# A change to a kernel

A Trainium2 kernel in raw Bass. Each change is traced through the code before it is run; then its result is given, and at the end why.

## The inputs

From the reference program:

~~~python
kernel_name = 'mk_flamingo_gated_d2_seqx_r2_a54e1a'
~~~

The reference program's inputs, by name, type and shape:

~~~text
x: float32 [8, 224, 512]
ctx_1024: float32 [8, 750, 512]
mask_BxSxS2_bf1: bool [8, 224, 750]
g_xattn: float32 [2]
g_ffn: float32 [2]
L0_xattn_Wq: float32 [512, 512]
L0_xattn_Wk: float32 [512, 512]
L0_xattn_Wv: float32 [512, 512]
L0_xattn_Wo: float32 [512, 512]
L0_ffn_w1: float32 [2048, 512]
L0_ffn_conv_w: float32 [2048, 1, 3]
L0_ffn_conv_b: float32 [2048]
L0_ffn_w2: float32 [512, 2048]
L1_xattn_Wq: float32 [512, 512]
L1_xattn_Wkv: float32 [512, 1024]
L1_xattn_Wo: float32 [512, 512]
L1_ffn_w_gate: float32 [1408, 512]
L1_ffn_w_up: float32 [1408, 512]
L1_ffn_w_down: float32 [512, 1408]
~~~

## The kernel

This version passes the check below. Parts that the changes do not touch are left out, as marked.

~~~python
from contextlib import ExitStack
import concourse.bass as bass
from concourse import mybir
F32 = mybir.dt.float32
BF16 = mybir.dt.bfloat16
I32 = mybir.dt.int32
U8 = mybir.dt.uint8
ALU = mybir.AluOpType
ACT = mybir.ActivationFunctionType
AX = mybir.AxisListType
P = 128
B, S, D, M = 8, 224, 512, 750
HALF = S // 2
KC = D // P
# ... lines 15 to 17 left out
EPS = 1e-5
MASKED = 2.0 ** 100
SPLIT_TERMS = ((0, 0), (0, 1), (1, 0))
class Chain:
    def __init__(self, eng, sem):
        self.eng, self.sem, self.base, self.k = eng, sem, 0, 0
    def link(self, ins):
        ins.then_inc(self.sem, 1)
        self.k += 1
        self.eng.wait_ge(self.sem, self.base + self.k)
    def enter_loop(self, i, per_turn):
        self.before = self.base + self.k
        self.per_turn = per_turn
        self.base, self.k = i * per_turn + self.before, 0
    def leave_loop(self, turns):
        assert self.k == self.per_turn, ("links in a turn", self.k)
        self.base, self.k = self.before + turns * self.per_turn, 0
def inverse_root(link, v, y, t):
    nc_v = link.nc.vector
    link(nc_v.tensor_scalar(v, v, EPS, None, ALU.add))
    link(nc_v.tensor_scalar(t.bitcast(I32), v.bitcast(I32), 1, None, ALU.logical_shift_right))
    link(nc_v.tensor_scalar(y.bitcast(I32), t.bitcast(I32), -1.0, float(0x5F3759DF), ALU.mult, ALU.add))
    for _ in range(3):
        link(nc_v.scalar_tensor_tensor(t, y, -0.5, y, ALU.mult, ALU.mult))
        link(nc_v.tensor_tensor(t, t, v, ALU.mult))
        link(nc_v.scalar_tensor_tensor(y, t, 1.5, y, ALU.add, ALU.mult))
# ... lines 44 to 49 left out
    def __init__(self, index, parity, last=None):
        self.index, self.parity, self.number = index, parity, last
# ... lines 52 to 59 left out
def cross_attention(nc, tag, x_in, x_out, ctx_t, weights, gate, masks, H):
    DK = D // H
    HC = H // KC
    G = HC // 2
    GROUPS = H // G
    VW = 2 * DK + 1
    scale = float(DK) ** -0.5
    stacked = DK == 32
    H2 = H // 2
    def quarter_units(q, b):
        kq = b + 1 if q < 3 else b + 2
        cc = (q + 1) % KC
# ... lines 72 to 84 left out
        if (b + 1).exists():
            turn = ((0, 1, 2), (3,), (4, 5), ()) if stacked else ((0, 1), (2,), (3, 4, 5), ())
# ... lines 87 to 92 left out
        use = (2, 0) if len(units) <= 2 * HC else (2, 0, 1, 3)
# ... lines 94 to 103 left out
    def prologue_steps(b):
        steps = [("X", 0, b), ("X", 1, b)]
        for cc in range(KC):
            steps += [("K", (cc, 0), b), ("K", (cc, 1), b), ("Q", cc, b)]
        for h in range(H):
            steps += [("heads", h, b)]
            steps += [("V", j, b) for j in range(NJ) if j * H // NJ == h]
            if h in (H2, H2 + 1):
                steps += [("X", h - H2, b + 1)]
            if h == H2 + 1:
                steps += [("M", 0, b)]
        return steps + [("M", 1, b), ("K", (0, 0), b + 1), ("K", (0, 1), b + 1), ("Q", 0, b + 1)]
    with ExitStack() as ctx:
        def sb(name, shape, dt):
# ... lines 118 to 125 stand in the diff
        k_tmp = sb("k_tmp", [P, 2, 2, M], BF16)
        q_tmp = sb("q_tmp", [P, 2, 2, S], BF16)
        k_st = sb("k_st", [P, 2, 16 * M], BF16)
        q_st = sb("q_st", [P, 2, 16 * S], BF16)
        v_st = sb("v_st", [P, 2, NJ, H, VW], BF16)
        p32 = sb("p32", [P, 2, NJ * S], F32)
        p_hl = sb("p_hl", [P, 2, 2, NJ * S], BF16)
        xin = sb("xin", [HALF, 2, D], F32)
        xn = sb("xn", [HALF, 2, D], F32)
        xnT = sb("xnT", [P, 2, KC, S], BF16)
        stats = sb("stats", [HALF, 2, 6], F32)
        mv = sb("mv", [HALF, 2, 2], F32)
        root = sb("root", [HALF, 7, 2], F32)
        bearer = sb("bearer", [HALF, 2], F32)
# ... lines 140 to 162 left out
        def fresh_queries(bank, k):
            t = bank.rearrange("p (c s) -> p c s", c=KC)
            return t[:, :, 0 if k == 0 else 2 * P - S:P]
        def maxima_banks(b, h, s):
            return (sm, psum[:, 0:2, :], psum[:, 2:4, :])[(2 * h + s) % 3] if b.number == 0 else sm
        w_in = [sem(f"w_in{n}") for n in range(4)]
        g_in, ctx_in, x_in_s, xres_in = sem("g_in"), sem("ctx_in"), sem("x_in"), sem("xres_in")
# ... lines 170 to 175 stand in the diff
        ctx_hi, ctx_split = sem("ctx_hi"), sem("ctx_split")
        xn_ready = sem("xn_ready")
        unit_mm, unit_hi, unit_done = sem("unit_mm"), sem("unit_hi"), sem("unit_done")
        st_ready, exp_done, phi_done, plo_done, pv_done = (
            sem("st_ready"), sem("exp_done"), sem("phi_done"), sem("plo_done"), sem("pv_done"))
        moments, roots = sem("moments"), sem("roots")
        sm_ready, sm_done, o_done = sem("sm_ready"), sem("sm_done"), sem("o_done")
# ... lines 183 to 189 stand in the diff
        class Units:
            def __init__(self, per_row=UBODY):
                self.base, self.k, self.per_row, self.start = 0, 0, per_row, 0
            def next(self):
                self.k += 1
                return self.base + self.k
            def bank(self):
                return banks[:, (self.start + self.k) % 2, :]
            def enter_loop(self, i):
                self.before = self.base + self.k
                self.base, self.k, self.start = self.before + i * (2 * self.per_row), 0, self.before
            def leave_loop(self):
                assert self.k == 2 * self.per_row, (self.k, self.per_row)
                self.base, self.k = self.before + PAIRS * 2 * self.per_row, 0
# ... lines 204 to 227 left out
        if stacked:
# ... lines 229 to 233 left out
        block = ctx.enter_context(nc.Block())
        @block.sync
        def _(sp):
            def load_weights():
                for n in range(4):
                    stage = k_st[:, n // 2, :].bitcast(F32)[:, (n % 2) * KC * D:(n % 2 + 1) * KC * D]
                    sp.dma_start(stage.rearrange("p (c n) -> p c n", c=KC),
# ... lines 241 to 246 stand in the diff
                sp.sem_inc(sp_steps, 1)
            def load_ctx(b, kh):
                at = 0 if b.number == 0 else value(b.index)
                if not (b.number == 0 and kh == 0):
                    sp.wait_ge(ctx_split, value(b.index * 2 + kh))
                    settle()
                sp.dma_start(c32[:, :, :], ctx_t[bass.ds(at, 1), :, :, kh * MK:(kh + 1) * MK].rearrange(
                    "o p c m -> p (o c) m")).then_inc(ctx_in, 16)
            def load_x(b):
                if b.number == 0:
                    at = 0
                else:
                    at = value(b.index)
                    sp.wait_ge(xn_ready, at)
# ... lines 261 to 276 left out
            def load_residual(b):
                at, sent = value(b.index), value(b.index * 32 + 1)
                sp.wait_ge(out_sent, sent)
                settle()
                sp.dma_start(xo[:, :, :], x_in[bass.ds(at, 1), :, :, :].rearrange(
                    "o s p d -> p (o s) d")).then_inc(xres_in, 16)
            def store(b, s, n_done):
                at, n_done = value(b.index), value(n_done)
                sp.wait_ge(unit_done, n_done)
# ... lines 286 to 302 stand in the diff
                    c0 = (0 if stacked else 8) + g * H2
                    dst = q_st[m_row + part:m_row + part + 1, b.parity, c0 * S:(c0 + H2) * S]
                    sp.dma_start(dst.rearrange("o (h s) -> o h s", h=H2),
                                 m_parts[:, g, part, :]).then_inc(m_in[g], 16)
            def after_unit(unit):
# ... lines 308 to 316 stand in the diff
                    store(b, k, n)
            def prologue(b):
                load_x(b + 1)
                load_ctx(b + 1, 0)
                for step in prologue_steps(b):
# ... lines 322 to 325 left out
                    if step == ("M", 1, b):
# ... lines 327 to 341 left out
            row = Item(0, 0, 0)
            load_x(row)
            load_ctx(row, 0)
            load_weights()
            load_ctx(row, 1)
            load_masks(row)
            sp.wait_ge(w_hi, 4)
# ... lines 349 to 356 stand in the diff
        def _(pool):
            chain = Chain(pool, pool_own)
            chain.link(nc.gpsimd.memset(ident[:, :], 0.0))
            nc.gpsimd.affine_select(out=ident[:, :], in_=ident[:, :], compare_op=ALU.not_equal, fill=1.0, base=0,
                                    pattern=[[-1, P]], channel_multiplier=1).then_inc(preset, 1)
            nc.gpsimd.memset(root[:, 4, :], EPS)
            nc.gpsimd.memset(root[:, 5, :], -0.5)
            chain.link(nc.gpsimd.memset(root[:, 6, :], 1.5))
            nc.gpsimd.memset(v_st[:, :, :, :, DK:DK + 1], 1.0).then_inc(preset, 1)
            def row_roots(b):
                v, y, t, half_v, eps, minus_half, three_halves = (root[:, k, :] for k in range(7))
                pool.wait_ge(moments, b.index + 1)
                if b.number != 0:
                    pool.wait_ge(xn_ready, b.index)
# ... lines 371 to 380 left out
                ins.then_inc(roots, 1)
# ... lines 382 to 393 left out
            def quarter(q, b):
                if b.exists():
                    for h in range(q * HC, (q + 1) * HC):
# ... lines 397 to 402 left out
                        nc.gpsimd.tensor_tensor(p_hl[0:MC, h % 2, 1, :], p32[0:MC, h % 2, :],
                                                p_hl[0:MC, h % 2, 0, :], ALU.subtract).then_inc(plo_done, 1)
            walk(pool.Fori, quarter, prologue, lambda i: chain.enter_loop(i, 2 * 9), lambda: chain.leave_loop(PAIRS))
        @block.scalar
        def _(act):
# ... lines 408 to 421 left out
            def mask_bias(b):
                if masks:
                    act.wait_ge(mask_in, (b.index + 1) * 16)
                    if b.number is None or b.number >= 2:
                        act.wait_ge(sm_done, (b.index - 1) * (2 * H))
                    nc.scalar.activation(mask_b[:, b.parity, :, :], mask8[:, :, :], ACT.Copy, scale=MASKED,
                                         bias=-MASKED).then_inc(mask_ready, 1)
            def mask_bias_t(b):
                if masks:
                    act.wait_ge(maskT_in, (b.index + 1) * 16)
                    if b.number is None or b.number >= 2:
                        act.wait_ge(st_ready, b.index * H)
                    nc.scalar.activation(maskT_b[:, b.parity, :, :], maskT8[:, :, :], ACT.Copy, scale=MASKED,
                                         bias=-MASKED).then_inc(mask_ready, 1)
            def unit_hi_part(unit):
                kind, k, b = unit
# ... lines 438 to 444 left out
                if kind == "K":
                    cc, kh = k
                    if b.number is None or b.number > 0 or cc >= 2:
                        moved = b.index + 1 if cc >= 2 else b.index
                        act.wait_ge(st_in[(cc - 2) % KC], moved * (N_ST_DMA * 16))
# ... lines 450 to 452 left out
                elif kind == "V":
                    if k == 0 and (b.number is None or b.number >= 2):
                        act.wait_ge(pv_done, (b.index - 1) * H)
# ... lines 456 to 467 left out
            def exponentials(b, h):
                hd = b.index * H + h
                par = h % 2
                act.wait_ge(st_ready, H + hd + 1)
# ... lines 472 to 521 left out
        def _(dve):
            own = Chain(dve, dve_own)
# ... lines 524 to 526 left out
            def split_weights():
                for n in range(4):
# ... lines 529 to 531 left out
                    nc.vector.tensor_tensor(hl[:, 1, :], stage, hl[:, 0, :], ALU.subtract).then_inc(w_lo, 1)
            def row_moments(b):
# ... lines 534 to 538 left out
                nc.vector.bn_aggr(mv[:, 1, :], stats[:, 1, :]).then_inc(moments, 1)
            def normalise(b):
                dve.wait_ge(roots, b.index + 1)
# ... lines 542 to 544 left out
                ins.then_inc(xn_ready, 1)
            def split_ctx(b, kh):
                cols = slice(kh * MK, (kh + 1) * MK)
                dve.wait_ge(ctx_hi, b.index * 2 + kh + 1)
                nc.vector.tensor_tensor(chl[:, 1, :, cols], c32[:, :, :], chl[:, 0, :, cols],
                                        ALU.subtract).then_inc(ctx_split, 1)
            def unit_lo_part(unit):
                kind, k, b = unit
# ... lines 553 to 556 left out
                if kind == "OP":
                    dve.wait_ge(unit_mm, n)
                    dve.wait_ge(xres_in, (b.index + 1) * 16)
                    nc.vector.scalar_tensor_tensor(xo[:, k, :], bank[0:HALF, :], tg[0:HALF, 0:1], xo[:, k, :],
                                                   ALU.mult, ALU.add).then_inc(unit_done, 1)
                    return
                dve.wait_ge(unit_hi, his.next())
                if kind == "K":
                    cc, kh = k
# ... lines 566 to 606 left out
            def outputs(b, g):
                dve.wait_ge(pv_done, b.index * H + (g + 1) * G)
# ... lines 609 to 613 left out
                nc.vector.tensor_tensor(dst, acc[:, :, :, 0:DK], o_rec[:, :, :].unsqueeze(3).broadcast_to(
                    [P, 2, G, DK]), ALU.mult).then_inc(o_done, 1)
# ... lines 616 to 633 left out
            def quarter(q, b):
# ... lines 635 to 637 left out
                for j in range(HC):
# ... lines 639 to 647 left out
                    if (h - 1) % G == 0:
                        row, done = (b, h - 2) if h >= 2 else (b + -1, H - 2 + h)
# ... lines 650 to 672 left out
        def _(pe):
            units = Units()
            pe.sem_inc(st_ready, H)
# ... lines 676 to 687 left out
            def unit_products(unit):
                kind, k, b = unit
# ... lines 690 to 694 left out
                if kind == "X" and k == 0:
                    pe.wait_ge(xn_ready, b.index + 1)
                if kind == "OT" and k == 0:
                    pe.wait_ge(o_done, (b.index + 1) * GROUPS)
                if kind == "M":
                    pe.wait_ge(sm_done, (b.index * H + (k + 1) * H2) * 2)
                if kind == "OP" and k == 0:
                    pe.wait_ge(unit_done, n - 1)
                elif not (isinstance(n, int) and n <= 2):
                    pe.wait_ge(unit_done, n - 2)
                if kind == "K":
                    cc, kh = k
# ... lines 707 to 728 left out
            def scores_t(b, h):
                hd = b.index * H + h
                if h % HC == 0:
                    pe.wait_ge(st_in[h // HC], (b.index + 1) * (N_ST_DMA * 16))
# ... lines 733 to 748 left out
            def scores(b, h, s):
                if h % HC == 0 and s == 0:
                    pe.wait_ge(st_in[h // HC], (b.index + 1) * (N_ST_DMA * 16))
# ... lines 752 to 764 left out
            def values(b, h):
# ... lines 766 to 768 left out
                if h % G == 0 and not (b.number == 0 and h == 0):
                    pe.wait_ge(o_done, b.index * GROUPS + h // G)
                for s in range(2):
                    c0 = (s * G + h % G) * VW
# ... lines 773 to 788 left out
            def quarter(q, b):
                slots = slots_of(q, b)
                for j in range(HC):
# ... lines 792 to 800 left out
                    if h < 2 and (b + -1).exists():
                        values(b + -1, H - 2 + h)
# ... lines 803 to 807 left out
                        scores(b + 1, h, 1)
                    for unit in slots[4 * j + 3]:
                        unit_products(unit)
# ... lines 811 to 819 stand in the diff
    NG = FC // GC
    RING = 4
    W = F * D // P
    with ExitStack() as ctx:
        def sb(name, shape, dt):
            return ctx.enter_context(nc.sbuf_tensor(f"{tag}_{name}", shape, dt))
        def pb(name, shape, dt=F32):
            return ctx.enter_context(nc.psum_tensor(f"{tag}_{name}", shape, dt))
        def sem(name):
            return ctx.enter_context(nc.semaphore(f"{tag}_{name}"))
        w32 = sb("w32", [P, 2, W], F32)
        w1q = sb("w1q", [P, KC, F], BF16)
# ... lines 832 to 843 left out
        xin = sb("xin", [HALF, 2, D], F32)
        xn = sb("xn", [HALF, 2, D], F32)
        xq = sb("xq", [HALF, 2, D], BF16)
        stats = sb("stats", [HALF, 2, 6], F32)
        mv = sb("mv", [HALF, 2, 2], F32)
        root = sb("root", [HALF, 3, 2], F32)
# ... lines 850 to 870 left out
        up = pb("up", [P, 2, 512])
# ... lines 872 to 876 left out
        w_in = [[sem(f"w_in{n}_{q}") for q in range(4)] for n in range(2)]
        small_in, x_in_s, xres_in, out_sent = sem("small_in"), sem("x_in"), sem("xres_in"), sem("out_sent")
# ... lines 879 to 881 left out
        xn_ready, xq_ready, xT_ready, xqT_ready, dB_mm, dB_ready = (
            sem("xn_ready"), sem("xq_ready"), sem("xT_ready"), sem("xqT_ready"), sem("dB_mm"), sem("dB_ready"))
# ... lines 884 to 888 left out
        h_scaled, hq_ready, down_ready, y_ready = sem("h_scaled"), sem("hq_ready"), sem("down_ready"), sem("y_ready")
        dve_own, pool_own = sem("dve_own"), sem("pool_own")
        QH = FC // 2
        def turns(engine_loop, turn, enter=None, leave=None):
            turn(0, 0)
            with engine_loop(0, (B - 2) // 2) as i:
                if enter:
                    enter(i)
                for n in range(2):
                    turn(i * 2 + (1 + n), 1 - n)
            if leave:
                leave()
            turn(B - 1, 1)
            turn(B, 0)
        def in_range(b):
            return not isinstance(b, int) or 0 <= b < B
        def quantise_weight(engine, own, n, wq, cols=slice(0, W)):
# ... lines 906 to 912 left out
        def _(sp):
            sp.dma_start(xin[:, :, :], x_in[0:1, :, :, :].rearrange("o s p d -> p (o s) d")).then_inc(x_in_s, 16)
            sp.dma_start(cw[:, :, :], conv_w).then_inc(small_in, 16)
            sp.dma_start(cb[:, :], conv_b).then_inc(small_in, 16)
            sp.dma_start(g_sb[:, :], gate.partition_broadcast(P)).then_inc(small_in, 16)
# ... lines 918 to 924 left out
            def turn(b, par):
                if in_range(b + 1):
                    sp.wait_ge(xn_ready, b + 1)
# ... lines 928 to 934 left out
                sp.dma_start(xres[:, :, :], x_in[bass.ds(b - 1, 1), :, :, :].rearrange(
                    "o s p d -> p (o s) d")).then_inc(xres_in, 16)
                for s in range(2):
                    sp.wait_ge(y_ready, (b - 1) * 2 + s + 2)
                    sp.sem_inc(sp_steps, 1)
                    sp.dma_start(x_out[bass.ds(b - 1, 1), s:s + 1, :, :].rearrange("o s p d -> p (o s d)"),
                                 xo[:, s, :]).then_inc(out_sent, 16)
            turns(sp.Fori, turn)
# ... lines 943 to 948 stand in the diff
            pool.wait_ge(preset, 2)
            nc.gpsimd.affine_select(out=ident[:, :], in_=ident[:, :], compare_op=ALU.not_equal, fill=1.0, base=0,
                                    pattern=[[-1, P]], channel_multiplier=1).then_inc(preset, 1)
# ... lines 952 to 959 left out
            def turn(b, par):
                if in_range(b - 1):
                    pool.wait_ge(sB_ready, b)
                    for q in range(2):
                        part = h[:, 1 - par, q * QH:(q + 1) * QH, :]
                        nc.gpsimd.tensor_tensor(part, part, sB[:, :].unsqueeze(1).broadcast_to([P, QH, S]),
                                                ALU.mult).then_inc(h_scaled, 1)
            turns(pool.Fori, turn)
        @block.scalar
        def _(act):
# ... lines 970 to 986 left out
            def turn(b, par):
                for g in range(NG if in_range(b) else 0):
# ... lines 989 to 992 left out
                    for c in range(GC):
                        ch = g * GC + c
                        src = conv[:, g % 2, c * S:(c + 1) * S]
# ... lines 996 to 1011 left out
        def _(dve):
            own = Chain(dve, dve_own)
# ... lines 1014 to 1024 left out
            def normalise(b):
# ... lines 1026 to 1028 left out
                ins.then_inc(xn_ready, 1)
                dve.wait_ge(xn_ready, b + 1)
                link(nc.vector.tensor_reduce(amax[:, :], xn[:, :, :], AX.X, ALU.max, apply_absolute_value=True))
                link(nc.vector.tensor_scalar(amax[:, :], amax[:, :], 1e-5, None, ALU.max))
            def quantise(b):
# ... lines 1034 to 1039 left out
                nc.vector.tensor_scalar(xq[:, :, :], xn[:, :, :], -ROUND, None, ALU.add).then_inc(xq_ready, 1)
# ... lines 1041 to 1049 left out
            for n in range(2):
# ... lines 1051 to 1055 left out
                nc.vector.tensor_reduce(w_sum[:, n:n + 1], part_sums[:, :], AX.X, ALU.add).then_inc(sums_ready, 1)
# ... lines 1057 to 1059 left out
                nc.vector.reciprocal(w_scale[:, n:n + 1], w_mean[:, n:n + 1]).then_inc(scale_ready, 1)
                if n == 0:
                    dve.wait_ge(scale_ready, 1)
                    quantise_weight(nc.vector, own, 0, w1q).then_inc(w_ready[0], 1)
# ... lines 1064 to 1068 left out
            def finish_group(b, par, g):
                dve.wait_ge(th_ready, b * NG + g + 1)
                nc.vector.scalar_tensor_tensor(h[:, par, g * GC:(g + 1) * GC, :], th[:, g % RING, :, :], 1.0,
                                               t[:, g % RING, :, :], ALU.add, ALU.mult).then_inc(h_ready, 1)
# ... lines 1073 to 1098 left out
            def round_hidden(b, par, q):
                dve.wait_ge(h_scaled, b * 2 + q + 1)
                part = slice(q * QH, (q + 1) * QH)
                nc.vector.tensor_scalar(hqT[:, part, :], h[:, par, part, :], ROUND, -ROUND, ALU.add,
                                        ALU.add).then_inc(hq_ready, 1)
            def add_residual(b):
                dve.wait_ge(xres_in, (b + 1) * 16)
                dve.wait_ge(out_sent, b * 32 + 1)
                for s in range(2):
                    dve.wait_ge(down_ready, b * 2 + s + 1)
                    nc.vector.scalar_tensor_tensor(xo[:, s, :], down[0:HALF, s, :], dq2[:, s:s + 1], xres[:, s, :],
                                                   ALU.mult, ALU.add).then_inc(y_ready, 1)
            def turn(b, par):
                if in_range(b):
                    dve.wait_ge(dB_ready, b + 1)
                for g in range(NG):
# ... lines 1115 to 1125 left out
                    if g == NG - 2 and isinstance(b, int) and b == 0:
                        quantise_weight(nc.vector, own, 1, w2q, slice(0, W // 2)).then_inc(w_ready[1], 1)
# ... lines 1128 to 1143 left out
        def _(pe):
# ... lines 1145 to 1150 left out
            def prepare(b):
                pe.wait_ge(xq_ready, b + 1)
# ... lines 1153 to 1188 left out
            def turn(b, par):
# ... lines 1190 to 1202 left out
                if in_range(b - 1):
                    pe.wait_ge(w_ready[1], 2)
                    for s in range(2):
                        for c in range(FC):
                            if s == 0 and c % QH == 0:
                                pe.wait_ge(hq_ready, (b - 1) * 2 + c // QH + 1)
# ... lines 1209 to 1218 left out
                    ins.then_inc(hmT_ready, 1)
            prepare(0)
            pe.wait_ge(w_ready[0], 1)
# ... lines 1222 to 1235 stand in the diff
    return a.rearrange("p (k j) -> p k j", j=16)
def fp4_rescale(engine, dst, t, scales):
    return engine.tensor_tensor(in_blocks(dst), in_blocks(t), scales.unsqueeze(2).broadcast_to(
        [t.shape[0], t.shape[1] // 16, 16]), ALU.mult)
def fp4_ffn(nc, tag, x_in, x_out, w_gate, w_up, w_down, gate):
    F = w_gate.shape[0]
    FC = F // P
    T = B * S // P
    GROUPS = [(0, 512), (512, 512), (1024, F - 1024)]
    TR = [(0, 4), (4, 4), (8, 3)]
    NG = len(GROUPS)
    x_in = x_in.rearrange("b s p d -> (b s p) d").rearrange("(t p) d -> t p d", p=P)
    x_out = x_out.rearrange("b s p d -> (b s p) d").rearrange("(t p) d -> t p d", p=P)
    with ExitStack() as ctx:
        def sb(name, shape, dt):
            return ctx.enter_context(nc.sbuf_tensor(f"{tag}_{name}", shape, dt))
        def pb(name, shape, dt=F32):
            return ctx.enter_context(nc.psum_tensor(f"{tag}_{name}", shape, dt))
        def sem(name):
            return ctx.enter_context(nc.semaphore(f"{tag}_{name}"))
        NW = KC * D
# ... lines 1257 to 1263 stand in the diff
        tg = sb("tg", [P, 1], F32)
        ident = sb("ident", [P, P], F32)
        xin = sb("xin", [P, D], F32)
# ... lines 1267 to 1283 stand in the diff
        gp = pb("gp", [P, NG, 512])
        up = pb("up", [P, NG, 512])
        tb = pb("tb", [P, 512])
        down = pb("down", [P, 512])
        w_banks = [tb[:, :], gp[:, 0, :], gp[:, 1, :], gp[:, 2, :]]
        w_in = [sem(f"w_in{n}") for n in range(4)]
        w_scaled, w_quant, wt_mm, wt_hi, wt_done = (
            sem("w_scaled"), sem("w_quant"), sem("wt_mm"), sem("wt_hi"), sem("wt_done"))
# ... lines 1292 to 1297 stand in the diff
        h_scaled, hq_ready = sem("h_scaled"), sem("hq_ready")
        down_ready, y_ready = sem("down_ready"), sem("y_ready")
        def piece(n):
            w, (f0, m) = (w_gate, w_up, w_down)[n // NG], TR[n % NG]
            if n < 2 * NG:
                return w[f0 * P:(f0 + m) * P, :].rearrange("(c p) n -> p c n", p=P), (m, D)
            return w[:, f0 * P:(f0 + m) * P].rearrange("(c p) n -> p c n", p=P), (KC, m * P)
        def adds_on_gpsimd(n):
            return n % 3 == 1
        def staged(n, buffers):
            c, cols = piece(n)[1]
            return buffers[:, n % buffers.shape[1], 0:c * cols]
        def weight_blocks(n):
            c, cols = piece(n)[1]
            view = staged(n, w32).rearrange("p (c n) -> p c n", c=c)
            f0, m = TR[n % NG]
            if n < 2 * NG:
                return [([view[:, f, k * P:(k + 1) * P] for f in range(m)],
                         lambda part, k=k: gu[:, n // NG, part, k, f0 * P:(f0 + m) * P]) for k in range(KC)]
            return [([view[:, k, f * P:(f + 1) * P] for k in range(KC)],
                     lambda part, f=f: wd[:, part, f0 + f, :]) for f in range(m)]
# ... lines 1319 to 1325 left out
        def turns(engine_loop, turn, enter=None, leave=None):
            turn(0, 0)
            with engine_loop(0, (T - 4) // 2) as i:
                if enter:
                    enter(i)
                for n in range(2):
                    turn(i * 2 + (1 + n), 1 - n)
            if leave:
                leave()
            for t in range(T - 3, T + 1):
                turn(t, t % 2)
        def number_known(t):
            return isinstance(t, int)
        def in_range(t):
            return not number_known(t) or 0 <= t < T
        block = ctx.enter_context(nc.Block())
        @block.sync
        def _(sp):
            for n in range(NP):
# ... lines 1345 to 1347 left out
                sp.dma_start(staged(n, w32).rearrange("p (c n) -> p c n", c=c), src).then_inc(w_in[n % 4], 16)
                if n == 0:
                    sp.dma_start(g_sb[:, :], gate.partition_broadcast(P)).then_inc(g_in, 16)
                    sp.dma_start(xin[:, :], x_in[0, :, :]).then_inc(x_in_s, 16)
            for t in (1, 2):
                sp.wait_ge(xn_ready, t)
                sp.dma_start(xin[:, :], x_in[t, :, :]).then_inc(x_in_s, 16)
            sp.sem_inc(out_sent, 1)
            def turn(t, par):
                if in_range(t + 3):
                    sp.wait_ge(xn_ready, t + 3)
# ... lines 1359 to 1361 left out
                if in_range(t - 1):
                    sp.wait_ge(out_sent, (t - 1) * 16 + 1)
                    sp.sem_inc(sp_steps, 1)
                    sp.dma_start(xo[:, :], x_in[bass.ds(t - 1, 1), :, :].rearrange(
# ... lines 1366 to 1368 left out
                    sp.dma_start(x_out[bass.ds(t - 1, 1), :, :].rearrange("o p d -> p (o d)"),
                                 xo[:, :]).then_inc(out_sent, 16)
            turns(sp.Fori, turn)
            sp.wait_ge(out_sent, T * 16 + 1)
        @block.gpsimd
        def _(pool):
            own = Chain(pool, pool_own)
            nc.gpsimd.memset(ident[:, :], 0.0).then_inc(preset, 1)
# ... lines 1377 to 1382 stand in the diff
                if adds_on_gpsimd(n):
# ... lines 1384 to 1412 stand in the diff
            nc.scalar.activation(tg[:, :], g_sb[:, :], ACT.Tanh).then_inc(gate_ready, 1)
            k = 0
            for n in range(NP):
                for src, dst in weight_blocks(n):
                    act.wait_ge(wt_mm, k + 1)
                    nc.scalar.activation(dst(0), w_banks[k % 4][:, 0:len(src) * P], ACT.Copy).then_inc(wt_hi, 1)
# ... lines 1419 to 1429 left out
            def h_hi(t, g):
                act.wait_ge(tb_mm, h_use(t + 1, g))
                f0, m = TR[g]
                nc.scalar.activation(hqT[:, 0, f0:f0 + m, :].rearrange("p c s -> p (c s)"), tb[:, 0:m * P],
                                     ACT.Copy).then_inc(tb_hi, 1)
            def turn(t, par):
# ... lines 1436 to 1446 left out
            turns(act.Fori, turn)
        @block.vector
        def _(dve):
            own = Chain(dve, dve_own)
            link = Linker(nc, own)
            def w_scale(n):
                dve.wait_ge(w_in[n % 4], (n // 4 + 1) * 16)
# ... lines 1454 to 1461 stand in the diff
                ins.then_inc(w_scaled, 1)
            def w_lo(n):
                k = blocks_before[n]
                for src, dst in weight_blocks(n):
                    dve.wait_ge(wt_hi, k + 1)
# ... lines 1467 to 1487 stand in the diff
                                        xqT[:, 0, :, :].rearrange("p c s -> p (c s)"),
                                        ALU.subtract).then_inc(tb_done, 1)
            def make_h(t, par, g):
                c0, w = GROUPS[g]
                dve.wait_ge(th_ready, t * NG + g + 1)
                dst = h[:, par, c0:c0 + w]
                nc.vector.scalar_tensor_tensor(dst, th[:, g, 0:w], 1.0, gp[:, g, 0:w], ALU.add,
# ... lines 1495 to 1506 stand in the diff
                nc.vector.tensor_tensor(hqT[:, 1, f0:f0 + m, :].rearrange("p c s -> p (c s)"), tb[:, 0:m * P],
                                        hqT[:, 0, f0:f0 + m, :].rearrange("p c s -> p (c s)"),
                                        ALU.subtract).then_inc(tb_done, 1)
# ... lines 1510 to 1522 stand in the diff
                        x_scale(t + 3)
                if in_range(t + 2):
                    x_lo(t + 2)
                if in_range(t - 1):
                    dve.wait_ge(xres_in, t * 16)
                    dve.wait_ge(down_ready, t)
                    nc.vector.scalar_tensor_tensor(xo[:, :], down[:, :], tg[:, 0:1], xo[:, :], ALU.mult,
                                                   ALU.add).then_inc(y_ready, 1)
            dve.sem_inc(y_ready, 1)
            for n in range(NP):
                w_scale(n)
# ... lines 1534 to 1545 stand in the diff
                make_h(0, 0, g)
            x_lo(1)
            turns(dve.Fori, turn, lambda i: own.enter_loop(i, 2 * FFN1_LINKS),
                  lambda: own.leave_loop((T - 4) // 2))
        @block.tensor
        def _(pe):
            pe.wait_ge(preset, 2)
            k = 0
            for n in range(NP):
                pe.wait_ge(w_quant, n + 1)
                for src, _ in weight_blocks(n):
# ... lines 1557 to 1563 left out
            def x_transpose(t):
                pe.wait_ge(xq_ready, t + 1)
# ... lines 1566 to 1570 left out
            def gate_up(t, g):
# ... lines 1572 to 1575 left out
                c0, w = GROUPS[g]
# ... lines 1577 to 1582 left out
            def h_transpose(t, par, g):
                if g == 0:
                    pe.wait_ge(hq_ready, t + 1)
                pe.wait_ge(tb_done, h_use(t + 1, g) - 1)
                f0, m = TR[g]
# ... lines 1588 to 1591 left out
            def turn(t, par):
# ... lines 1593 to 1605 left out
                                                   start=(c == 0 and j == 0), stop=(c == FC - 1 and j == 2))
                    ins.then_inc(down_ready, 1)
            x_transpose(0)
            for g in range(NG):
# ... lines 1610 to 1621 stand in the diff
def kernel(x, ctx_1024, mask_BxSxS2_bf1, g_xattn, g_ffn, L0_xattn_Wq, L0_xattn_Wk, L0_xattn_Wv, L0_xattn_Wo,
           L0_ffn_w1, L0_ffn_conv_w, L0_ffn_conv_b, L0_ffn_w2, L1_xattn_Wq, L1_xattn_Wkv, L1_xattn_Wo,
           L1_ffn_w_gate, L1_ffn_w_up, L1_ffn_w_down):
# ... lines 1625 to 1629 left out
    arrays = {
        "x": lay(np.asarray(x).reshape(B, 2, HALF, D)),
        "ctx_t": lay(np.asarray(ctx_1024).reshape(B, M, KC, P).transpose(0, 3, 2, 1)),
# ... lines 1633 to 1658 left out
~~~

## The check

Each version is built for the chip and then run in the instruction-level simulator with its race detector on. The run must end, and the outputs must be finite and agree with the reference within bounds. A version can fail by a data race, a semaphore race, a deadlock, NaN or inf, wrong values, a read of memory that it has not written, or a refusal by the build. The simulator fills memory that was never written with NaN and refuses most reads of bytes that still belong to an earlier tile. The race detector takes semaphore waits and drains, with what follows from them, as order. Queue order serves between TensorE's matmuls and transposes, except in the row-tile case below; on another engine it does not order a compute instruction's write after an earlier compute instruction's read, whatever the distance. It also counts as data races, when nothing orders them, two engines on one PSUM bank and 32-partition quadrant, reads included; two matmuls from different row tiles of one tiling mode into one bank and quadrant; and two Pool instructions in which different Q7 cores both read or both write the same 16 partitions, the cores being counted from each operand's start partition. A wait on an engine's compute instruction covers its earlier compute instructions. Most reads of SBUF or PSUM bytes last written under another tensor's name are refused, padding included.

## Change 1, to the kernel above

~~~diff
--- before.py
+++ after.py
@@ -118,8 +118,12 @@
             return ctx.enter_context(nc.sbuf_tensor(f"{tag}_{name}", shape, dt))
         def pb(name, shape):
             return ctx.enter_context(nc.psum_tensor(f"{tag}_{name}", shape, F32))
+        sems = []
         def sem(name):
-            return ctx.enter_context(nc.semaphore(f"{tag}_{name}"))
+            sems.append(nc.alloc_semaphore(f"{tag}_{name}"))
+            return sems[-1]
+        q_dram = nc.dram_tensor(f"{tag}_q", (KC, 2, P, S), BF16, kind="Internal").ap()
+        k_dram = nc.dram_tensor(f"{tag}_k", (KC, 2, P, M), BF16, kind="Internal").ap()
         w_sb = sb("w", [P, 4, 2, KC, D], BF16)
         c32 = sb("c32", [P, KC, MK], F32)
         chl = sb("chl", [P, 2, KC, M], BF16)
@@ -170,6 +174,7 @@
         st_in = [sem(f"st_in{c}") for c in range(KC)]
         m_in = [sem(f"m_in{g}") for g in range(2)]
         out_sent = sem("out_sent")
+        kq_sent = sem("kq_sent")
         sp_steps = sem("sp_steps")
         preset = sem("preset")
         w_hi, w_lo, gate_ready = sem("w_hi"), sem("w_lo"), sem("gate_ready")
@@ -183,7 +188,7 @@
         dve_own, pool_own = sem("dve_own"), sem("pool_own")
         if masks:
             mask_in, maskT_in, mask_ready = sem("mask_in"), sem("maskT_in"), sem("mask_ready")
-        N_ST_DMA = 6 * HC
+        N_ST_DMA = 6
         mid = Item(3, 1)
         UBODY = sum(len(quarter_units(q, b) + last_unit(q, b)) for q, b in ((2, mid), (3, mid), (0, mid + 1), (1, mid + 1)))
         PAIRS = (B - 2) // 2
@@ -241,6 +246,7 @@
                                  weights[n].rearrange("(c p) n -> p c n", p=P)).then_inc(w_in[n], 16)
             sp.dma_start(g_sb[:, :], gate.partition_broadcast(P)).then_inc(g_in, 16)
             units = Units()
+            n_sent = Units(KC)
             def value(v):
                 return v if isinstance(v, int) else sp.snap(v)
             def settle():
@@ -286,17 +292,25 @@
                 settle()
                 sp.dma_start(x_out[bass.ds(at, 1), s:s + 1, :, :].rearrange(
                     "o s p d -> p (o s d)"), xo[:, s, :]).then_inc(out_sent, 16)
-            def regroup(b, cc, n_done, stack, tmp, width, parts):
+            def send_k(cc, n_done):
                 sp.wait_ge(unit_done, n_done)
+                sp.dma_start(k_dram[cc].rearrange("a p m -> p a m"), k_tmp[:, cc % 2, :, :]).then_inc(kq_sent, 16)
+            def send_q_and_regroup(b, cc, n_done):
+                n_done, n_both = value(n_done), value(n_sent.next() * 32)
+                n_used = value((b.index - 1) * H + (cc + 1) * HC)
+                sp.wait_ge(unit_done, n_done)
+                sp.dma_start(q_dram[cc].rearrange("a p s -> p a s"), q_tmp[:, cc % 2, :, :]).then_inc(kq_sent, 16)
+                sp.wait_ge(kq_sent, n_both)
                 if b.number is None or b.number >= 2:
-                    n_used = value((b.index - 1) * H + (cc + 1) * HC)
                     settle()
                     sp.wait_ge(st_ready, n_used)
-                for (row, col), part in zip(((0, 0), (32, 0), (64, 0)) if stacked else ((0, 0), (64, 0), (0, 8)), parts):
-                    for h in range(HC):
-                        c0 = col + cc * HC + h
-                        sp.dma_start(stack[row:row + DK, b.parity, c0 * width:(c0 + 1) * width],
-                                     tmp[h * DK:(h + 1) * DK, cc % 2, part, :]).then_inc(st_in[cc], 16)
+                for stack, tmp, width, parts in ((k_st, k_dram, M, (0, 1, 0)), (q_st, q_dram, S, (0, 0, 1))):
+                    for (row, col), part in zip(((0, 0), (32, 0), (64, 0)) if stacked else ((0, 0), (64, 0), (0, 8)),
+                                                parts):
+                        c0 = col + cc * HC
+                        sp.dma_start(stack[row:row + DK, b.parity, c0 * width:(c0 + HC) * width].rearrange(
+                            "p (h n) -> p h n", h=HC), tmp[cc, part].rearrange(
+                            "(h p) n -> p h n", h=HC)).then_inc(st_in[cc], 16)
             def move_maxima(b, g, n_done):
                 sp.wait_ge(unit_done, n_done)
                 for part in range(3):
@@ -308,9 +322,9 @@
                 kind, k, b = unit
                 n = units.next()
                 if kind == "K" and k[1] == 1:
-                    regroup(b, k[0], value(n), k_st, k_tmp, M, (0, 1, 0))
+                    send_k(k[0], value(n))
                 elif kind == "Q":
-                    regroup(b, k, value(n), q_st, q_tmp, S, (0, 0, 1))
+                    send_q_and_regroup(b, k, n)
                 elif kind == "M":
                     move_maxima(b, k, n)
                 elif kind == "OP":
@@ -349,8 +363,10 @@
             sp.wait_ge(w_lo, 4)
             def enter(i):
                 units.enter_loop(i)
+                n_sent.enter_loop(i)
             def leave():
                 units.leave_loop()
+                n_sent.leave_loop()
             walk(sp.Fori, quarter, prologue, enter, leave)
             sp.wait_ge(out_sent, B * 2 * 16 + 1)
         @block.gpsimd
@@ -811,9 +827,10 @@
                 for unit in last_unit(q, b):
                     unit_products(unit)
             walk(pe.Fori, quarter, prologue, units.enter_loop, units.leave_loop)
+    return sems
 LINKS_PER_ROW = 44 - 14
 ROUND = 1.5 * 2.0 ** 23
-def bit_ffn(nc, tag, x_in, x_out, w1T, conv_w, conv_b, w2T, gate):
+def bit_ffn(nc, tag, x_in, x_out, w1T, conv_w, conv_b, w2T, gate, old_sems):
     F = w1T.shape[1]
     FC = F // P
     GC = 2
@@ -943,6 +960,7 @@
             sp.wait_ge(out_sent, B * 2 * 16 + 1)
         @block.gpsimd
         def _(pool):
+            nc.clear_and_free_semaphores(old_sems)
             nc.gpsimd.memset(ones[:, :], 1.0).then_inc(preset, 1)
             pool.wait_ge(preset, 1)
             nc.gpsimd.memset(ident[:, :], 0.0).then_inc(preset, 1)
@@ -1222,14 +1240,19 @@
             turns(pe.Fori, turn)
 FFN0_LINKS = 28
 STEP = 1.5 * 2.0 ** 22
-def fp4_scale(link, src, mags, scales, unscales, powers, t, floor):
+def fp4_scale(link, src, scales, small, powers, t, floor):
+    fp4_divide(link, src, scales, small, t, floor)
+    return fp4_powers(link, powers, t)
+def fp4_divide(link, src, scales, small, t, floor):
     nv = link.nc.vector
     blocks = [src.shape[0], src.shape[1] // 16, 16]
-    link(nv.tensor_reduce(mags, in_blocks(src), AX.X, ALU.max, apply_absolute_value=True))
-    link(nv.tensor_scalar(scales, mags, 1.0 / 6.0, floor, ALU.mult, ALU.max))
-    link(nv.reciprocal(unscales, scales))
-    link(nv.tensor_scalar(unscales, unscales, 1.0 - 2.0 ** -22, None, ALU.mult))
-    link(nv.tensor_tensor(in_blocks(t), in_blocks(src), unscales.unsqueeze(2).broadcast_to(blocks), ALU.mult))
+    link(nv.tensor_reduce(small, in_blocks(src), AX.X, ALU.max, apply_absolute_value=True))
+    link(nv.tensor_scalar(scales, small, 1.0 / 6.0, floor, ALU.mult, ALU.max))
+    link(nv.reciprocal(small, scales))
+    link(nv.tensor_scalar(small, small, 1.0 - 2.0 ** -22, None, ALU.mult))
+    link(nv.tensor_tensor(in_blocks(t), in_blocks(src), small.unsqueeze(2).broadcast_to(blocks), ALU.mult))
+def fp4_powers(link, powers, t):
+    nv = link.nc.vector
     link(nv.tensor_scalar(powers.bitcast(I32), t.bitcast(I32), 0x7F800000, None, ALU.bitwise_and))
     return nv.tensor_scalar(powers, powers, 1.0, STEP, ALU.max, ALU.mult)
 def in_blocks(a):
@@ -1257,7 +1280,7 @@
         w32 = sb("w32", [P, 4, NW], F32)
         wt = sb("wt", [P, 2, NW], F32)
         wp = sb("wp", [P, 2, NW], F32)
-        w_small = sb("w_small", [P, 2, 3, NW // 16], F32)
+        w_scales = sb("w_scales", [P, 2, NW // 16], F32)
         gu = sb("gu", [P, 2, 2, KC, F], BF16)
         wd = sb("wd", [P, 2, FC, D], BF16)
         g_sb = sb("g", [P, 1], F32)
@@ -1267,17 +1290,20 @@
         xn = sb("xn", [P, D], F32)
         xt = sb("xt", [P, D], F32)
         xp = sb("xp", [P, D], F32)
-        x_small = sb("x_small", [P, 3, D // 16], F32)
+        x_scales = sb("x_scales", [P, D // 16], F32)
+        x_small = sb("x_small", [P, D // 16], F32)
         xq = sb("xq", [P, D], F32)
+        bearer = sb("bearer", [P, 1], F32)
         stats = sb("stats", [P, 6], F32)
         mv = sb("mv", [P, 2], F32)
-        root = sb("root", [P, 3, 1], F32)
+        root = sb("root", [P, 7], F32)
         xqT = sb("xqT", [P, 2, KC, P], BF16)
         th = sb("th", [P, NG, 512], F32)
         h = sb("h", [P, 2, F], F32)
         ht = sb("ht", [P, F], F32)
         hp = sb("hp", [P, F], F32)
-        h_small = sb("h_small", [P, 3, F // 16], F32)
+        h_scales = sb("h_scales", [P, F // 16], F32)
+        h_small = sb("h_small", [P, F // 16], F32)
         hq = sb("hq", [P, 2, F], F32)
         hqT = sb("hqT", [P, 2, FC, P], BF16)
         xo = sb("xo", [P, D], F32)
@@ -1292,6 +1318,7 @@
         g_in, x_in_s, xres_in, out_sent = sem("g_in"), sem("x_in"), sem("xres_in"), sem("out_sent")
         sp_steps, preset, gate_ready = sem("sp_steps"), sem("preset"), sem("gate_ready")
         dve_own, pool_own = sem("dve_own"), sem("pool_own")
+        moments, roots = sem("moments"), sem("roots")
         xn_ready, x_scaled, xq_ready = sem("xn_ready"), sem("x_scaled"), sem("xq_ready")
         tb_mm, tb_hi, tb_done = sem("tb_mm"), sem("tb_hi"), sem("tb_done")
         gu_ready, th_ready, gated, h_made = sem("gu_ready"), sem("th_ready"), sem("gated"), sem("h_made")
@@ -1377,6 +1404,9 @@
             pool.wait_ge(preset, 1)
             nc.gpsimd.affine_select(out=ident[:, :], in_=ident[:, :], compare_op=ALU.not_equal, fill=1.0, base=0,
                                     pattern=[[-1, P]], channel_multiplier=1).then_inc(preset, 1)
+            nc.gpsimd.memset(root[:, 4:5], EPS)
+            nc.gpsimd.memset(root[:, 5:6], -0.5)
+            own.link(nc.gpsimd.memset(root[:, 6:7], 1.5))
             for n in range(NP):
                 pool.wait_ge(w_scaled, n + 1)
                 t, p = staged(n, wt), staged(n, wp)
@@ -1384,29 +1414,48 @@
                     own.link(nc.gpsimd.tensor_tensor(t, t, p, ALU.add))
                 own.link(nc.gpsimd.tensor_tensor(t, t, p, ALU.subtract))
                 fp4_rescale(nc.gpsimd, staged(n, w32), t,
-                            w_small[:, n % 2, 1, 0:t.shape[1] // 16]).then_inc(w_quant, 1)
+                            w_scales[:, n % 2, 0:t.shape[1] // 16]).then_inc(w_quant, 1)
+            def x_root(t):
+                v, y, r, half_v, eps, minus_half, three_halves = (root[:, k:k + 1] for k in range(7))
+                pool.wait_ge(moments, t + 1)
+                if not (number_known(t) and t == 0):
+                    pool.wait_ge(xn_ready, t)
+                own.link(nc.gpsimd.tensor_tensor(v, mv[:, 1:2], eps, ALU.add))
+                nc.gpsimd.tensor_tensor(y, v, minus_half, ALU.pow)
+                own.link(nc.gpsimd.tensor_tensor(half_v, v, minus_half, ALU.mult))
+                for n in range(2):
+                    own.link(nc.gpsimd.tensor_tensor(r, y, y, ALU.mult))
+                    own.link(nc.gpsimd.tensor_tensor(r, r, half_v, ALU.mult))
+                    own.link(nc.gpsimd.tensor_tensor(r, r, three_halves, ALU.add))
+                    ins = nc.gpsimd.tensor_tensor(y, y, r, ALU.mult)
+                    if n == 0:
+                        own.link(ins)
+                ins.then_inc(roots, 1)
             def x_round(t):
                 pool.wait_ge(x_scaled, t + 1)
                 own.link(nc.gpsimd.tensor_tensor(xt[:, :], xt[:, :], xp[:, :], ALU.add))
                 own.link(nc.gpsimd.tensor_tensor(xt[:, :], xt[:, :], xp[:, :], ALU.subtract))
                 if not (number_known(t) and t == 0):
                     pool.wait_ge(tb_mm, x_use(t - 3))
-                fp4_rescale(nc.gpsimd, xq[:, :], xt[:, :], x_small[:, 1, :]).then_inc(xq_ready, 1)
+                fp4_rescale(nc.gpsimd, xq[:, :], xt[:, :], x_scales[:, :]).then_inc(xq_ready, 1)
             def h_round(t, par):
                 pool.wait_ge(h_scaled, t + 1)
                 own.link(nc.gpsimd.tensor_tensor(ht[:, :], ht[:, :], hp[:, :], ALU.add))
                 own.link(nc.gpsimd.tensor_tensor(ht[:, :], ht[:, :], hp[:, :], ALU.subtract))
                 if not (number_known(t) and t <= 1):
                     pool.wait_ge(tb_mm, h_use(t - 1, NG - 1))
-                fp4_rescale(nc.gpsimd, hq[:, par, :], ht[:, :], h_small[:, 1, :]).then_inc(hq_ready, 1)
+                fp4_rescale(nc.gpsimd, hq[:, par, :], ht[:, :], h_scales[:, :]).then_inc(hq_ready, 1)
             def turn(t, par):
+                if in_range(t + 3):
+                    x_root(t + 3)
                 if in_range(t):
                     h_round(t, par)
                 if in_range(t + 3):
                     x_round(t + 3)
             for t in range(3):
+                x_root(t)
                 x_round(t)
-            turns(pool.Fori, turn, lambda i: own.enter_loop(i, 2 * 4), lambda: own.leave_loop((T - 4) // 2))
+            turns(pool.Fori, turn, lambda i: own.enter_loop(i, 2 * (4 + 9)), lambda: own.leave_loop((T - 4) // 2))
         @block.scalar
         def _(act):
             act.wait_ge(g_in, 16)
@@ -1454,8 +1503,8 @@
                 if n >= 2:
                     dve.wait_ge(w_quant, n - 1)
                 src, t, p = staged(n, w32), staged(n, wt), staged(n, wp)
-                m, s, u = (w_small[:, n % 2, k, 0:src.shape[1] // 16] for k in range(3))
-                ins = fp4_scale(link, src, m, s, u, p, t, 1e-12)
+                blocks = src.shape[1] // 16
+                ins = fp4_scale(link, src, w_scales[:, n % 2, 0:blocks], up[:, n % 2, 0:blocks], p, t, 1e-12)
                 if not adds_on_gpsimd(n):
                     link(ins)
                     ins = nc.vector.tensor_tensor(t, t, p, ALU.add)
@@ -1467,21 +1516,20 @@
                     nc.vector.tensor_tensor(dst(1), w_banks[k % 4][:, 0:len(src) * P], dst(0),
                                             ALU.subtract).then_inc(wt_done, 1)
                     k += 1
-            def x_normalise(t):
+            def x_moments(t):
                 dve.wait_ge(x_in_s, (t + 1) * 16)
                 link(nc.vector.bn_stats(stats[:, :], xin[:, :]))
-                nc.vector.memset(root[:, 2, :], 0.0)
-                link(nc.vector.bn_aggr(mv[:, :], stats[:, :]))
-                link(nc.vector.tensor_copy(root[:, 0, :], mv[:, 1:2]))
-                inverse_root(link, root[:, 0, :], root[:, 1, :], root[:, 2, :])
-                nc.vector.tensor_scalar(xn[:, :], xin[:, :], mv[:, 0:1], root[:, 1, :], ALU.subtract,
+                nc.vector.memset(bearer[:, :], 0.0)
+                nc.vector.bn_aggr(mv[:, :], stats[:, :]).then_inc(moments, 1)
+            def x_normalise(t):
+                dve.wait_ge(roots, t + 1)
+                nc.vector.tensor_scalar(xn[:, :], xin[:, :], mv[:, 0:1], root[:, 1:2], ALU.subtract,
                                         ALU.mult).then_inc(xn_ready, 1)
             def x_scale(t):
                 dve.wait_ge(xn_ready, t + 1)
                 if not (number_known(t) and t == 0):
                     dve.wait_ge(xq_ready, t)
-                fp4_scale(link, xn[:, :], x_small[:, 0, :], x_small[:, 1, :], x_small[:, 2, :], xp[:, :], xt[:, :],
-                          1e-12).then_inc(x_scaled, 1)
+                fp4_scale(link, xn[:, :], x_scales[:, :], x_small[:, :], xp[:, :], xt[:, :], 1e-12).then_inc(x_scaled, 1)
             def x_lo(t):
                 dve.wait_ge(tb_hi, x_use(t - 2))
                 nc.vector.tensor_tensor(xqT[:, 1, :, :].rearrange("p c s -> p (c s)"), tb[:, :],
@@ -1495,12 +1543,13 @@
                                                ALU.mult).then_inc(gated, 1)
                 dve.wait_ge(gated, t * NG + g + 1)
                 nc.vector.tensor_tensor(dst, dst, up[:, g, 0:w], ALU.mult).then_inc(h_made, 1)
-            def h_scale(t, par):
+            def h_divide(t, par):
                 dve.wait_ge(h_made, (t + 1) * NG)
                 if not (number_known(t) and t == 0):
                     dve.wait_ge(hq_ready, t)
-                fp4_scale(link, h[:, par, :], h_small[:, 0, :], h_small[:, 1, :], h_small[:, 2, :], hp[:, :],
-                          ht[:, :], 2e-12).then_inc(h_scaled, 1)
+                fp4_divide(link, h[:, par, :], h_scales[:, :], h_small[:, :], ht[:, :], 2e-12)
+            def h_powers():
+                fp4_powers(link, hp[:, :], ht[:, :]).then_inc(h_scaled, 1)
             def h_lo(t, g):
                 f0, m = TR[g]
                 dve.wait_ge(tb_hi, h_use(t + 1, g))
@@ -1510,13 +1559,17 @@
             def turn(t, par):
                 if in_range(t - 1):
                     h_lo(t - 1, 0)
+                if in_range(t + 3):
+                    x_moments(t + 3)
                 if in_range(t):
-                    h_scale(t, par)
+                    h_divide(t, par)
                 for g in range(NG):
+                    if g < NG - 1 and in_range(t - 1):
+                        h_lo(t - 1, g + 1)
+                    if g == 0 and in_range(t):
+                        h_powers()
                     if in_range(t + 1):
                         make_h(t + 1, 1 - par, g)
-                    if g < NG - 1 and in_range(t - 1):
-                        h_lo(t - 1, g + 1)
                     if g == 0 and in_range(t + 3):
                         x_normalise(t + 3)
                     if g == 1 and in_range(t + 3):
@@ -1534,12 +1587,14 @@
                 if n >= 2:
                     w_lo(n - 2)
             for t in range(2):
+                x_moments(t)
                 x_normalise(t)
                 x_scale(t)
                 w_lo(NP - 2 + t)
             dve.wait_ge(gate_ready, 1)
             link(nc.vector.tensor_scalar(tg[:, :], tg[:, :], 0.5, None, ALU.mult))
             x_lo(0)
+            x_moments(2)
             x_normalise(2)
             x_scale(2)
             for g in range(NG):
@@ -1610,12 +1665,12 @@
                 gate_up(0, g)
             x_transpose(1)
             turns(pe.Fori, turn)
-FFN1_LINKS = 27
+FFN1_LINKS = 13
 def program(nc, x, ctx_t, mask, mask_t, g_xattn, g_ffn, Wq0T, Wk0T, Wv0T, Wo0T, w1T, conv_w, conv_b, w2T,
             Wq1, Wkv1, Wo1, w_gate, w_up, w_down, out):
     x1, x2, x3 = (nc.dram_tensor(f"x{n}", (B, 2, HALF, D), F32, kind="Internal").ap() for n in (1, 2, 3))
-    cross_attention(nc, "a0", x, x1, ctx_t, (Wq0T, Wk0T, Wv0T, Wo0T), g_xattn[0:1], None, 16)
-    bit_ffn(nc, "f0", x1, x2, w1T, conv_w, conv_b, w2T, g_ffn[0:1])
+    a0_sems = cross_attention(nc, "a0", x, x1, ctx_t, (Wq0T, Wk0T, Wv0T, Wo0T), g_xattn[0:1], None, 16)
+    bit_ffn(nc, "f0", x1, x2, w1T, conv_w, conv_b, w2T, g_ffn[0:1], a0_sems)
     cross_attention(nc, "a1", x2, x3, ctx_t, (Wq1, Wkv1[:, 0:D], Wkv1[:, D:2 * D], Wo1), g_xattn[1:2],
                     (mask, mask_t), 8)
     fp4_ffn(nc, "f1", x3, out, w_gate, w_up, w_down, g_ffn[1:2])
~~~

### Trace

1. Inventory in diff order.
 - Attention: `sem` now uses `nc.alloc_semaphore` and records into `sems`; `q_dram`, `k_dram` and `kq_sent` are new.
 - `N_ST_DMA` goes from 6·HC to 6; `n_sent = Units(KC)` is new. `regroup` splits into `send_k` and `send_q_and_regroup`, through DRAM. Semaphores are returned.
 - `bit_ffn`: gpsimd clears and frees `old_sems`.
 - `fp4_scale` splits into divide and powers; its unscales now overwrite `small`.
 - `fp4_ffn`: `w_scales` replaces `w_small`, with scratch in PSUM `up`; `x_small` and `h_small` shrink; `x_scales`, `h_scales`, `bearer`, a 7-column `root`, `moments` and `roots` are new.
 - The inverse root moves to gpsimd (`x_root`); DVE gets `x_moments`, a shorter `x_normalise`, `h_divide`, `h_powers`, and `h_lo` ahead of `make_h`. `FFN1_LINKS` is 13.

2. DMA count and shapes. `send_q_and_regroup` loops over two stacks and three parts, giving 6 DMAs on `st_in[cc]`, so 96 per row, which matches `N_ST_DMA * 16`. For H=16, HC=4 and DK=32, `"(h p) n -> p h n"` of [128, 750] gives [32, 4, 750]; the target slice is rows 32 by 4·750. For H=8, HC=2 gives [64, 2, n]. Columns `col + cc*HC` onward are the same ones the per-head loop covered.

3. Can the regroup read DRAM before the send lands? Each chunk posts 16 for K and 16 for Q, and `wait_ge(kq_sent, n_sent.next()*32)` asks for both in full. The first chunk waits 32, the second 64. The prologue issues four Qs plus Q0 of row 1, so its fifth wait is 160. The loop holds two rows, 8 Qs, matching `2 * per_row` with KC=4, and the base moves by 8 per trip. The body of `quarter_units` is left out; the prologue's K, K, Q order is printed. The full-count wait is what the Trainium skill's DMA page asks for between a DMA and one that reads its result.

4. Can a later row overwrite `k_dram[cc]` while an earlier row's regroup still reads it? The ACT K unit waits `st_in[(cc - 2) % KC]`. Row b's K(2) waits for `st_in[0]` of row b; row b+1's K(0) comes later, and `unit_done` reaches SP through ACT and DVE. For cc=2, row b+1's K(0) waits `st_in[2]` at row b, before K(2). The same waits free `k_tmp` and `q_tmp`, since every regroup follows its sends' completion. DRAM and temporaries are both ordered.

5. Stack reuse: the removed K regroup also waited `st_ready`. The K part now moves inside the Q routine, after `sp.wait_ge(st_ready, n_used)`, so both parts keep that wait. For cc=3 the value is b·H, that is all of row b-2 with the initial H; `move_maxima` for row b follows it with g=1, and with g=0 follows the cc=1 wait, which covers the first H2 heads. Could this deadlock? K(2) needs Q(0)'s regroup, issued earlier by SP; no wait points back.

6. Semaphore clear. SP's final DMA wait is on `out_sent`, and the PE waits consume `st_in`; the last `kq_sent` wait is in the last Q. The helper's internals are not printed. One attention list and one FFN list together stay far below 256, the core's count, of which some are reserved.

7. PSUM scratch in `w_scale`: `up[:, n % 2, 0:blocks]`, at most 2048/16 = 128 fp32, fits a bank. Are the operands legal? The writes are fp32 from VectorE; the broadcast multiply has SBUF `src` and one PSUM input, within the PSUM page's limit of one. PE's weight transposes use `tb` and `gp`, never `up`; `gate_up(0, …)` needs x(0), transposed after the weights, with its low part from `x_lo(0)`, later on DVE. gpsimd reads only `w_scales` in SBUF. The two buffers are guarded by `dve.wait_ge(w_quant, n - 1)`. First read of `up` follows the linked reduce.

8. `x_root` links: v, half_v (2), then 3+1, then 3, total 9. With `h_round` 2 and `x_round` 2, a turn gives 13 and two give 26 = `2 * (4 + 9)`. The unlinked `pow` sits before linked `half_v`, whose wait covers it before `y*y`. Constants in columns 4 to 6 are linked by the last memset. `row_roots` in attention unpacks the same seven names; its arithmetic lines are left out.

9. Reuse of `mv` and `root`. `x_root(t)` waits `moments` t+1 and `xn_ready` t, so normalise(t-1) has finished reading y. `bn_aggr` for t+1 overwrites `mv` after DVE waited `roots` t+1 (the gpsimd read) and, in `x_scale(t)`, `xn_ready` t+1 (its own read). That closes the write after read on one engine. `stats` is freed by the same `roots` wait. `xin` is reloaded only after `xn_ready`, which lies after both readers.

10. DVE links: x_moments 1, x_scale 6, fp4_divide 5, fp4_powers 1, total 13. The old 27 was 6+6+3+12, so the count agrees. `small` aliases magnitudes and unscales: `reciprocal(small, scales)` runs after the linked read of `small`. `h_scales`, `ht` and `hp` are rewritten only after `hq_ready` t, and `h_powers` comes after that.

11. Prologue trips. DVE moments(0) lets gpsimd x_root(0) run once its weight loop ends; x_scale(0) lets x_round(0) run. moments(1) needs x(1), loaded after `xn_ready` 1. roots 3 needs x_round(1), which waits for x_transpose(0); its xq exists and DVE has issued `w_lo(NP-1)` and `x_lo(0)` before normalise(2). No circle.

12. Middle turn: gpsimd x_root(t+3) needs only `h_lo(t-1, 0)` and x_moments on DVE; h_round(t) then needs `h_powers`, after `h_lo(t-1, 1)`. Does that `h_lo` need `make_h(t+1, 0)`? Its transpose waits `tb_done` for the previous group, and PE's gate work writes banks freed by row t's `make_h`. The PE and ACT turn orders are partly left out, but printed waits show no such need. In the last turns `in_range(t + 3)` fails alike on SP, gpsimd and DVE.

13. Space in f1: `w_small` 3072 bytes becomes 1024 and the small x and h buffers shrink; `root` and `bearer` add a few bytes.

14. No fault follows from the printed lines. The riskiest new access is the reuse of `k_dram` and `q_dram` across rows, closed by ACT's `st_in[(cc - 2) % KC]` wait; next is the unprinted clearing helper. The forecast is a pass.

Verdict before the run: it passes the check (chance of passing: 80 in 100).

### Result

The version passed the check. It also gave the right result on a Trainium2 chip.

## Why change 1 passed

A near version failed with a data race:

~~~text
PsumBankConflict: PSUM bank conflict (core 0): PE WRITE(f1_up) and the earlier DVE READ(f1_up) both use PSUM bank 5, partitions 0-31, and nothing orders them: the earlier instruction is DVE instruction #2455 and engine PE is only synchronized with DVE instructions through #2446.
Prior Instruction I-16611 : DVE TensorTensor wait:S[f1_dve_own]>=80 out=[dt.float32@f1_xt_set:[[512, 128], [1, 512]]] in=[dt.float32@f1_xn_set:[[512, 128], [1, 512]], dt.float32@f1_up_set+1496:[[1536, 128], [1, 32], [0, 16]]] op=AluOpType.mult  update:S[f1_dve_own]++1
[cut]
~~~

From that version to this one:

~~~diff
--- before.py
+++ after.py
@@ -1292,4 +1292,5 @@
         xp = sb("xp", [P, D], F32)
         x_scales = sb("x_scales", [P, D // 16], F32)
+        x_small = sb("x_small", [P, D // 16], F32)
         xq = sb("xq", [P, D], F32)
         bearer = sb("bearer", [P, 1], F32)
@@ -1303,4 +1304,5 @@
         hp = sb("hp", [P, F], F32)
         h_scales = sb("h_scales", [P, F // 16], F32)
+        h_small = sb("h_small", [P, F // 16], F32)
         hq = sb("hq", [P, 2, F], F32)
         hqT = sb("hqT", [P, 2, FC, P], BF16)
@@ -1311,6 +1313,4 @@
         down = pb("down", [P, 512])
         w_banks = [tb[:, :], gp[:, 0, :], gp[:, 1, :], gp[:, 2, :]]
-        spare = up[:, NG - 1, GROUPS[NG - 1][1]:512]
-        h_small, x_small = spare[:, 0:F // 16], spare[:, F // 16:F // 16 + D // 16]
         w_in = [sem(f"w_in{n}") for n in range(4)]
         w_scaled, w_quant, wt_mm, wt_hi, wt_done = (
@@ -1530,5 +1530,5 @@
                 if not (number_known(t) and t == 0):
                     dve.wait_ge(xq_ready, t)
-                fp4_scale(link, xn[:, :], x_scales[:, :], x_small, xp[:, :], xt[:, :], 1e-12).then_inc(x_scaled, 1)
+                fp4_scale(link, xn[:, :], x_scales[:, :], x_small[:, :], xp[:, :], xt[:, :], 1e-12).then_inc(x_scaled, 1)
             def x_lo(t):
                 dve.wait_ge(tb_hi, x_use(t - 2))
@@ -1548,5 +1548,5 @@
                 if not (number_known(t) and t == 0):
                     dve.wait_ge(hq_ready, t)
-                fp4_divide(link, h[:, par, :], h_scales[:, :], h_small, ht[:, :], 2e-12)
+                fp4_divide(link, h[:, par, :], h_scales[:, :], h_small[:, :], ht[:, :], 2e-12)
             def h_powers():
                 fp4_powers(link, hp[:, :], ht[:, :]).then_inc(h_scaled, 1)
~~~

The easiest place to break was the scratch for block maxima and reciprocals, which `x_scale` and `h_divide` use while PE produces gate and up products.

The near version put it in `up[:, NG - 1, GROUPS[NG - 1][1]:512]`. With F = 1408 the last group is 384 wide, so `h_small` took columns 384 to 471 and `x_small` 472 to 503. The message's offset 1496 is 2·512 + 384 + 88, the start of `x_small` in `f1_up`. DVE #2455, the multiply that ends `fp4_divide`, read it; a PE write to `up`, likely of `gate_up`, used the same bank 5. PE was ordered only through #2446.

The columns are disjoint, but the check, as the PSUM page does, counts bank and 32-partition quadrant, reads included. The page adds that such a collision raises an error on the chip and can corrupt data. The near version on a chip: not run.

Here `x_small = sb("x_small", [P, D // 16], F32)` and `h_small = sb("h_small", [P, F // 16], F32)` keep that scratch in SBUF, so no bank is shared. `w_scale` still uses `up[:, n % 2, 0:blocks]`, but only for the weights. Its reads precede `x_lo(0)` on DVE, and likely PE's first write of `up` waits for that; that wait is left out.

The trace in hindsight. The forecast was right. Step 7 tested the scratch that remains in `up`; step 10 took `small` in its SBUF form. Neither asked why `x_small` and `h_small` must stay out of PSUM, so the near version's risk is closed only in part.

False in a detail: step 8, "unpacks the same seven names". The third name is `t` in `row_roots` and `r` in `x_root`; nothing rests on it.

Incomplete: step 12, "needs only `h_lo(t-1, 0)` and x_moments on DVE". `x_root(t + 3)` also has `pool.wait_ge(xn_ready, t + 3)`, met by `x_normalise(t + 2)`, which DVE issues one turn before `x_moments(t + 3)`, so the conclusion stands.

Step 6's "far below 256" is a guess, since lists are left out. The clearing helper (step 6), PE's waits for `gate_up` (step 7) and the turn order (step 12) also rested on unprinted lines. The pass settles for the simulator that they raise no fault there; the chip run gave the right result. The counts 96, 9, 26, 13 and 27 recount correctly.

To carry over. When engine scratch is placed in unused columns of a PSUM tensor, check every other engine's access to that bank and 32-partition quadrant, since disjoint columns do not separate them; scratch used beside running matmuls needs another bank or quadrant, an order, or SBUF.
